# A change to a kernel

A Trainium2 kernel in raw Bass. Each change is traced through the code before it is run; then its result is given, and at the end why.

## The inputs

From the reference program:

~~~python
kernel_name = 'mk_decoder_preln_d2_seqx_r4_f83c89'
~~~

The reference program's inputs, by name, type and shape:

~~~text
x: float32 [16, 256, 256]
ctx_1024: float32 [16, 77, 256]
L0_attn_Wq_w: float32 [256, 256]
L0_attn_Wq_b: float32 [256]
L0_attn_Wk_w: float32 [256, 256]
L0_attn_Wk_b: float32 [256]
L0_attn_Wv_w: float32 [256, 256]
L0_attn_Wv_b: float32 [256]
L0_attn_convq_w: float32 [256, 256, 3]
L0_attn_convq_b: float32 [256]
L0_attn_convk_w: float32 [256, 256, 3]
L0_attn_convk_b: float32 [256]
L0_attn_qproj_w: float32 [256, 512]
L0_attn_qproj_b: float32 [256]
L0_attn_kproj_w: float32 [256, 512]
L0_attn_kproj_b: float32 [256]
L0_attn_tau1_w: float32 [512, 1, 3]
L0_attn_tau1_b: float32 [512]
L0_attn_tau2_w: float32 [16, 512, 1]
L0_attn_tau2_b: float32 [16]
L0_attn_del1_w: float32 [512, 1, 3]
L0_attn_del1_b: float32 [512]
L0_attn_del2_w: float32 [16, 512, 1]
L0_attn_del2_b: float32 [16]
L0_attn_out_w: float32 [256, 256]
L0_attn_out_b: float32 [256]
L0_xattn_Wq: float32 [256, 256]
L0_xattn_bq: float32 [256]
L0_xattn_Wk: float32 [256, 256]
L0_xattn_bk: float32 [256]
L0_xattn_Wv: float32 [256, 256]
L0_xattn_bv: float32 [256]
L0_xattn_Wp: float32 [256, 256]
L0_xattn_bp: float32 [256]
L0_ffn_W_router: float32 [8, 256]
L0_ffn_b_router: float32 [8]
L0_ffn_experts_inter: float32 [8, 256, 1024]
L0_ffn_experts_out: float32 [8, 1024, 256]
L1_attn_Wq: float32 [256, 256]
L1_attn_Wk: float32 [256, 256]
L1_attn_Wv: float32 [256, 256]
L1_attn_Wo: float32 [256, 256]
L1_xattn_w_cq: float32 [256]
L1_xattn_b_cq: float32 []
L1_xattn_w_c: float32 [256]
L1_xattn_b_c: float32 []
L1_xattn_w_q: float32 [256]
L1_xattn_b_q: float32 []
L1_xattn_W_l: float32 [256, 1024]
L1_xattn_b_l: float32 [256]
L1_ffn_gate_query: float32 [16, 256]
L1_ffn_log_temp: float32 []
L1_ffn_w1: float32 [16, 256, 1024]
L1_ffn_b1: float32 [16, 1024]
L1_ffn_w2: float32 [16, 1024, 256]
L1_ffn_b2: float32 [16, 256]
~~~

## The kernel

This version passes the check below. Parts that the changes do not touch are left out, as marked.

~~~python
from contextlib import ExitStack
import numpy as np
import concourse.bass as bass
from concourse import mybir
F32 = mybir.dt.float32
F16 = mybir.dt.float16
BF16 = mybir.dt.bfloat16
U32 = mybir.dt.uint32
ALU = mybir.AluOpType
ACT = mybir.ActivationFunctionType
AX = mybir.AxisListType
P = 128
B, S, D = 16, 256, 256
NT = S // P
TILES = B * NT
KT = D // P
H, DH = 16, 16
HP = H // 2
CTX = 77
# ... lines 20 to 42 left out
    def step(self, ins):
        ins.then_inc(self.sem, 1)
        self.n += 1
        return self.n
    def wait(self, n=None):
        n = self.n if n is None else n
        if n:
            self.eng.wait_ge(self.sem, n)
# ... lines 51 to 54 left out
def settle(eng, sig):
    eng.sem_inc(sig["settled"], 1)
# ... lines 57 to 63 left out
        self.before, self.now = before, now
        self.after = None if now is None else now + 1
# ... lines 66 to 79 left out
def stagger(eng, twins, front, half):
# ... lines 81 to 84 left out
    first, second, last = (Turn(n, n + 1) for n in (0, 1, B // 2 - 1))
# ... lines 86 to 92 left out
def stagger_ahead(eng, twins, front, half):
# ... lines 94 to 97 left out
    first, second, last = (Turn(n, n + 1) for n in (0, 1, B // 2 - 1))
# ... lines 99 to 106 left out
def value(eng, v):
    return v if isinstance(v, int) else eng.snap(v)
def split_product(pe, out, left, right, first, last):
    for n, (a, b) in enumerate(((0, 0), (0, 1), (1, 0))):
        mm = pe.matmul(out, left[a], right[b], start=first and n == 0, stop=last and n == 2)
    return mm
def tiles(t, n=NT):
    return t.rearrange("p (n w) -> p n w", n=n)
def const_table():
# ... lines 116 to 123 left out
    heads = (i[:, None] // DH == np.arange(8)[None, :])
# ... lines 125 to 149 left out
BIAS_AT, BIAS_COLS = columns([
# ... lines 151 to 159 left out
WB_AT, WB_COLS = columns([
# ... lines 161 to 163 left out
def attention_weights(nc, mem, dram):
    with ExitStack() as ctx:
        sig = Signals(nc, ctx)
# ... lines 167 to 171 left out
        left = ctx.enter_context(nc.sbuf_tensor("fold_left", [P, 2 * D], F32))
        banks = mem.banks
        first = WB_AT["x_q"][0]
        def w(name):
            a, z = WA_AT[name]
            return raw[:, a:z]
# ... lines 178 to 182 left out
        def part(fold, half, tap):
            return fold[:, (half * TAPS + tap) * D:(half * TAPS + tap + 1) * D]
        with nc.Block() as block:
# ... lines 186 to 253 left out
            def _(dve):
# ... lines 255 to 281 left out
                for s, (side, fold, bias) in enumerate(sides):
                    for k in range(TAPS):
                        for jh in range(KT):
                            high, low = (part(f, jh, k) for f in fold)
# ... lines 286 to 299 left out
                both, parts, here = mem.bias[:, 0:2 * D], mem.bias_parts[:, :], mem.const("ident")
# ... lines 301 to 334 left out
STACK = 64
# ... lines 336 to 353 left out
        sig = Signals(nc, ctx)
# ... lines 355 to 403 left out
def first_attention(nc, mem):
    with ExitStack() as ctx:
        sig = Signals(nc, ctx)
        folds = [[t[:, :].rearrange("p (h k o) -> p h k o", h=KT, k=TAPS) for t in parts]
                 for parts in (mem.fold_q, mem.fold_k)]
        w_v, w_o = [tiles(t[:, :], KT) for t in mem.w_v], tiles(mem.w("a_out"), KT)
        w_td = mem.w("a_td").rearrange("p (s c h) -> p s c h", s=2, c=4)
        dwc, dwb = COL_AT["dw"][0], COL_AT["dw_b"][0]
        def heads(a):
            return a.rearrange("p (h d) -> p h d", d=DH)
# ... lines 414 to 417 left out
        o_t = ctx.enter_context(nc.sbuf_tensor("a_o_t", [P, 4 * S], F32))
        taps = [ctx.enter_context(nc.sbuf_tensor(f"a_tap{k}", [P, 2 * S], F32)) for k in range(2)]
        twins = []
        for p in range(2):
            def sb(name, cols, dt=F32):
                return ctx.enter_context(nc.sbuf_tensor(f"a_{name}{p}", [P, cols], dt))
# ... lines 424 to 453 left out
        with nc.Block() as block:
            @block.tensor
            def _(pe):
                def bias(out, n):
                    return pe.matmul(out, mem.ones[:, :], mem.bias_parts[:, n * D:(n + 1) * D], start=False, stop=True)
# ... lines 459 to 473 left out
                def project_qk(u, i, n):
                    side, t, part = n // 4, n // 2 % 2, n % 2
# ... lines 476 to 513 left out
                def rows(u, i, s, before):
# ... lines 515 to 522 left out
                    for c2 in range(2):
                        for p in range(2):
                            part = slice(STACK * p, STACK * (p + 1))
# ... lines 526 to 533 left out
                def columns_of_scores(u, i, w, j, w_before, c):
# ... lines 535 to 544 left out
                    for kt in range(NT):
                        for p in range(2):
                            part = slice(STACK * p, STACK * (p + 1))
# ... lines 548 to 578 left out
                def output(u, i):
                    pe.wait_ge(u["on_t_copied"], i.now)
                    for t in range(NT):
                        for h in range(KT):
                            pe.matmul(u.high[:, t * D:(t + 1) * D], u.on_t_v[:, h, t * P:(t + 1) * P],
                                      w_o[:, h, :], start=h == 0, stop=False)
                        mm = bias(u.high[:, t * D:(t + 1) * D], 1)
                    mm.then_inc(u["out_made"], 1)
# ... lines 587 to 653 left out
                last = stagger_ahead(pe, twins, front, half)
# ... lines 655 to 658 left out
            def _(act):
                def norm(u, i):
                    act.wait_ge(u["td_made"], i.before)
                    for t in range(NT):
                        col = bass.ds((i.before * 2 + u.p) * NT + t, 1)
                        ins = act.activation(tiles(u.xn[:, :])[:, t, :],
                                             mem.x[:, bass.ds((i.before * 2 + u.p) * W2 + t * D, D)], ACT.Identity,
                                             bias=mem.shift[:, col], scale=mem.rstd[:, col])
                    ins.then_inc(u["xn_ready"], 1)
                def copy_v(u, i):
                    act.wait_ge(u["v_made"], i.now)
                    act.wait_ge(u["weighed"], i.count(4, 0))
                    act.activation(u.v_v[:, :, :, 0:DH], u.high.rearrange("p (t h d) -> p t h d", t=NT, d=DH),
                                   ACT.Copy).then_inc(u["v_ready"], 1)
                def copy_weighed(u, i, g):
                    act.wait_ge(u["weighed"], i.count(4, g + 1))
                    act.activation(u.o_t_v[:, g, :], u.o_bank[g % 2][:, 0:S], ACT.Copy).then_inc(u[f"o_t_ready{g}"], 1)
                def pad_x(u, i):
# ... lines 677 to 679 left out
                    act.activation(u.xp[:, :, 1:S + 1], tiles(other(u).low, KT), ACT.Copy).then_inc(u["x_pad_ready"], 1)
                    act.wait_ge(u["x_pad_ready"], i.now)
                    act.activation(u.x_parts[0][:, :, 1:S + 1], u.xp[:, :, 1:S + 1], ACT.Copy).then_inc(u["x_high"], 1)
# ... lines 683 to 685 left out
                def copy_td_parts(u, i):
                    act.wait_ge(u["td_parts_made"], i.now)
                    act.activation(u.td_parts[:, :], u.low, ACT.Copy).then_inc(u["td_parts_ready"], 1)
# ... lines 689 to 697 left out
                def copy_turned_keys(u, i):
                    act.wait_ge(u["k_t_made1"], i.now)
                    act.activation(u.kt_v[:, :, P:2 * P], fp16_bank(u.low), ACT.Copy).then_inc(u["k_t_ready1"], 1)
                def copy_again(u, i):
                    act.wait_ge(u["q_again_made0"], i.now)
                    act.activation(u.qt_v[:, :, 0:P], fp16_bank(u.high), ACT.Copy).then_inc(u["q_again_ready0"], 1)
# ... lines 704 to 710 left out
                def copy_o(u, i):
                    act.wait_ge(u["on_transposed"], i.now)
                    act.activation(on_t[:, :], u.low, ACT.Copy).then_inc(u["on_t_copied"], 1)
# ... lines 714 to 747 left out
                last = stagger_ahead(act, twins, front, half)
# ... lines 749 to 796 left out
            def _(dve):
                order = Order(dve, sig["dve_step"])
                def low_x(u, i):
                    dve.wait_ge(u["x_high"], i.now)
                    dve.wait_ge(u["v_made"], i.before)
                    dve.tensor_tensor(u.x_parts[1][:, :, 1:S + 1], u.xp[:, :, 1:S + 1], u.x_parts[0][:, :, 1:S + 1],
                                      ALU.subtract).then_inc(u["x_parts_ready"], 1)
# ... lines 804 to 831 left out
                def stack_keys(u, i):
# ... lines 833 to 838 left out
                    dve.tensor_tensor(kd[:, :, :, C_DELTA + 1], deltas, kd[:, :, :, C_DELTA],
                                      ALU.subtract).then_inc(u["k_stack_ready"], 1)
                def stack_queries(u, i):
                    dve.wait_ge(u["q_hi"], i.now)
                    dve.memset(u.qst[:, :, C_MAX:C_MAX + 2], 0.0)
                    dve.tensor_tensor(u.qst[:, :, 2 * DH:3 * DH], heads(u.qs[:, :]), u.qst[:, :, 0:DH],
                                      ALU.subtract).then_inc(u["q_stack_ready"], 1)
# ... lines 846 to 849 left out
                def copy_keys(u, i):
                    dve.wait_ge(u["k_t_made0"], i.now)
                    dve.tensor_copy(u.kt_v[:, :, 0:P], fp16_bank(u.high)).then_inc(u["k_t_ready0"], 1)
                def maximum(u, i, s):
# ... lines 854 to 856 left out
                    dve.tensor_reduce(u.nm[:, at:at + 4].rearrange("q (c p) -> q p c", p=2),
                                      u.rows_pair[s % 2].rearrange("q (p c k) -> q p c k", p=2, c=2), AX.X, ALU.max,
                                      negate=True).then_inc(u["max_taken"], 1)
                def stack_maxima(u, i):
# ... lines 861 to 863 left out
                    dve.tensor_tensor(u.qst[:, :, C_MAX + 1], u.nm[:, :], u.qst[:, :, C_MAX],
                                      ALU.subtract).then_inc(u["neg_max_ready"], 1)
                def copy_again(u, i):
                    dve.wait_ge(u["q_again_made1"], i.now)
                    dve.tensor_copy(u.qt_v[:, :, P:2 * P], fp16_bank(u.low)).then_inc(u["q_again_ready1"], 1)
                def take_weighed(u, i, g):
                    dve.wait_ge(u["weighed"], i.count(4, g + 1))
                    dve.tensor_copy(u.o_t_v[:, g, :], u.o_bank[g % 2][:, 0:S]).then_inc(u[f"o_t_ready{g}"], 1)
                def divide(u, i):
                    divide_by_sums(dve, u, i.now, order, u.ring_bank, u.rec, u.on)
                def update(u, i):
                    residual_add(dve, sig, mem, i.before * 2 + u.p, i.now, u["out_made"], u.high, None, order, None
                                 ).then_inc(u["x_updated"], 1)
                def front(w, j, v):
                    for u in twins:
                        low_x(u, j)
# ... lines 880 to 889 left out
                def half(u, i, w, j, w_before, v):
# ... lines 891 to 911 left out
                    if v:
                        low_x(u, v)
# ... lines 914 to 919 left out
                last = stagger_ahead(dve, twins, front, half)
                divide(twins[1], last)
                update(twins[1], last)
def divide_by_sums(dve, u, now, order, o_bank, rec, on, floor=None):
    for t in range(NT):
# ... lines 925 to 934 left out
        ins = dve.tensor_tensor(tiles(on[:, :])[:, t, :].rearrange("p (h d) -> p h d", d=DH), o[:, :, 0:DH],
                                r.unsqueeze(2).to_broadcast([P, H, DH]), ALU.mult)
    ins.then_inc(u["on_ready"], 1)
def cross_attention(nc, mem, dram):
# ... lines 939 to 945 stand in the diff
        bias_rows = mem.bias[:, rows_at:rows_at + 4 * D]
        bias_parts, ones = (ctx.enter_context(nc.sbuf_tensor("b_" + n, [P, w], BF16))
                            for n, w in (("bias_parts", 4 * D), ("ones", P)))
        thirds = [ctx.enter_context(nc.sbuf_tensor(f"b_third{k}", [P, 4 * D], BF16)) for k in range(3)]
        left = ctx.enter_context(nc.sbuf_tensor("b_left", [P, 4 * D], F32))
        twins = []
        for p in range(2):
            def sb(name, cols, dt=F32):
                return ctx.enter_context(nc.sbuf_tensor(f"b_{name}{p}", [P, cols], dt))
# ... lines 955 to 965 stand in the diff
        with nc.Block() as block:
            @block.sync
# ... lines 968 to 1001 stand in the diff
                    for h in range(KT):
                        mm = pe.matmul(u.bank[3][:, h * NX:(h + 1) * NX], u.k[0:CTX, h * P:(h + 1) * P],
                                       u.v_v[0:CTX, h, :], start=True, stop=True)
                    mm.then_inc(u["kv_made"], 1)
                def turn_e(u, i):
                    pe.wait_ge(u["e_ready"], i.now)
                    transpose_entry(pe, mem, u.bank[0], u.e[:, :]).then_inc(u["e_transposed"], 1)
                def weigh(u, i):
                    pe.wait_ge(u["e_t_ready"], i.now)
                    pe.wait_ge(u["kv_ready"], i.now)
                    for t in range(NT):
                        for h in range(KT):
                            mm = pe.matmul(u.weigh_bank[t][:, h, :], u.et_v[:, h, t * P:(t + 1) * P],
                                           u.kv_v[:, h, :], start=True, stop=True)
                    mm.then_inc(u["weighed"], 1)
                def turn_o(u, i):
# ... lines 1018 to 1053 stand in the diff
                act.preload_act_table(ACT.Exp)
                def norm(u, i):
                    act.wait_ge(u["xn_transposed"], i.before)
                    for t in range(NT):
                        col = bass.ds(i.before * 2 * NT + (u.p * NT + t), 1)
                        ins = act.activation(tiles(u.xn[:, :])[:, t, :],
                                             mem.x[:, bass.ds(i.before * 2 * W2 + (u.p * W2 + t * D), D)], ACT.Identity,
                                             bias=mem.shift[:, col], scale=mem.rstd[:, col])
# ... lines 1062 to 1068 stand in the diff
                    act.activation(u.v_v[0:CTX, :, 0:P], tiles(u.bank[0][0:CTX, D:2 * D], KT), ACT.Copy
                                   ).then_inc(u["v_ready"], 1)
                def exp_keys(u, i):
                    act.wait_ge(u["k_shifted"], i.now)
                    act.activation(u.k[0:CTX, :], u.k[0:CTX, :], ACT.Exp).then_inc(u["k_exp"], 1)
                def exp_queries(u, i):
                    act.wait_ge(u["q_shifted"], i.now)
                    act.activation(u.e[:, :], u.e[:, :], ACT.Exp).then_inc(u["e_ready"], 1)
                def copy_e(u, i):
                    act.wait_ge(u["e_transposed"], i.now)
# ... lines 1079 to 1103 stand in the diff
            def _(pool):
                pool.memset(ones[:, :], 1.0).then_inc(sig["ones_made"], 1)
                def soft_queries(u, i):
                    def blocks(a):
                        return a.rearrange("p (b a d) -> p b a d", b=NT * KT, d=DH)
                    pool.wait_ge(u["rec_ready"], i.now)
                    settle(pool, sig)
                    rec = u.rec[:, :].rearrange("p (b r) -> p b r", b=NT * KT)[:, :, 8:16]
# ... lines 1112 to 1121 stand in the diff
                order = Order(dve, sig["dve_step"])
                def split_bias(a, z):
                    here = mem.const("ident")
                    one, two, three = (t[:, a:z] for t in thirds)
                    rows, rest, parts = bias_rows[:, a:z], left[:, a:z], bias_parts[:, a:z]
                    order.step(dve.tensor_copy(one, rows))
                    order.wait()
                    order.step(dve.tensor_tensor(rest, rows, one, ALU.subtract))
# ... lines 1130 to 1132 left out
                    dve.tensor_tensor(three, rest, two, ALU.subtract)
                    order.step(dve.tensor_scalar(parts, one, here[:, 0:1], None, ALU.mult))
                    for k, third in ((1, two), (2, three)):
                        order.wait()
                        ins = dve.scalar_tensor_tensor(out=parts, in0=third, scalar=here[:, k:k + 1], in1=parts,
                                                       op0=ALU.mult, op1=ALU.add)
# ... lines 1139 to 1149 stand in the diff
                def scale_keys(u, i):
                    k = heads(u.k[0:CTX, :])
                    dve.wait_ge(u["k_exp"], i.now)
                    order.step(dve.tensor_reduce(u.ksum[0:CTX, :], k, AX.X, ALU.add))
                    order.wait()
                    order.step(dve.reciprocal(u.ksum[0:CTX, :], u.ksum[0:CTX, :]))
# ... lines 1156 to 1165 stand in the diff
                def mask(u, i):
                    dve.wait_ge(u["kv_made"], i.now)
# ... lines 1168 to 1173 stand in the diff
                        ins = dve.reciprocal(u.rec_v[:, t], u.weigh_bank[t][:, :, P:NW])
                    ins.then_inc(u["rec_ready"], 1)
                    dve.wait_ge(u["rec_ready"], i.now)
                    for t in range(NT):
                        ins = dve.tensor_tensor(
                            u.o[:, t * D:(t + 1) * D].rearrange("p (h a d) -> p h a d", h=KT, d=DH),
                            u.weigh_bank[t][:, :, 0:P].rearrange("p h (a d) -> p h a d", d=DH),
                            u.rec_v[:, t, :, 0:8].unsqueeze(3).to_broadcast([P, KT, 8, DH]), ALU.mult)
                    ins.then_inc(u["o_made"], 1)
                def add_queries(u, i):
                    dve.wait_ge(u["o_made"], i.now)
                    dve.wait_ge(u["qn_ready"], i.now)
                    dve.tensor_tensor(u.o[:, :], u.o[:, :], u.qn[:, :], ALU.add).then_inc(u["o_ready"], 1)
                def add_output(u, i):
                    dve.wait_ge(u["out_made"], i.now)
                    xb = mem.x[:, bass.ds(value(dve, i.before * 2 + u.p) * W2, W2)]
                    dve.tensor_tensor(xb, xb, u.bank[2], ALU.add).then_inc(u["x_added"], 1)
                def statistics(u, i):
                    dve.wait_ge(u["x_added"], i.now)
                    for t in range(NT):
                        at = value(dve, i.before * 2 + u.p) * NT + t
                        dve.bn_stats(mem.stats[:, bass.ds(at * 6, 6)], mem.x[:, bass.ds(at * D, D)])
                def front(w, j, v):
                    split_bias(0, 3 * D)
                    for u in twins:
# ... lines 1199 to 1218 stand in the diff
                    statistics(u, i)
                    if w:
                        order.restart()
                stagger_ahead(dve, twins, front, half)
def routed_experts(nc, mem, dram):
    with ExitStack() as ctx:
        token = ctx.enter_context(nc.sbuf_tensor("c_token", [P, E0 * CAP0 // P], U32))
# ... lines 1226 to 1232 left out
class EntryLogits:
    R = 4
    def __init__(self, nc, mem, dram, name, xn, ctx, weights, experts, stored):
        def sb(n, cols):
            return ctx.enter_context(nc.sbuf_tensor(f"{name}_{n}", [P, cols], F32))
        self.mem, self.dram, self.experts, self.stored = mem, dram, experts, stored
        self.sig = Signals(nc, ctx)
        self.xn = xn
        self.xn_t = [[sb(f"xn_t{g}{p}", KT * S) for p in range(self.R)] for g in range(2)]
# ... lines 1242 to 1248 left out
    def tensor(self, pe):
        sig, bank = self.sig, self.mem.banks
        def turn(g):
            for p in range(self.R):
                pe.wait_ge(sig["xn_ready"], g * self.R + p + 1)
                if g:
                    pe.wait_ge(sig["xn_t_ready"], (g - 1) * self.R + p + 1)
                transpose_entry(pe, self.mem, bank[p], self.xn[g * self.R + p][:, :]).then_inc(sig["turned"], 1)
        def multiply(g):
            pe.wait_ge(sig["w_ready"], 1)
            pe.wait_ge(sig["xn_t_ready"], (g + 1) * self.R)
            if g >= 2:
                pe.wait_ge(sig["by_expert_ready"], g - 1)
            for h in range(KT):
                for p in range(self.R):
                    mm = pe.matmul(bank[4 + g % 2][32 * p:32 * p + 32, 0:S], self.w[:, h * 32:(h + 1) * 32],
                                   tiles(self.xn_t[g % 2][p][:, :], KT)[:, h, :], start=h == 0, stop=h == KT - 1,
# ... lines 1266 to 1283 left out
    def scalar(self, act):
        sig = self.sig
        for b in range(B):
# ... lines 1287 to 1290 left out
            act.activation(self.xn_t[g % 2][p][:, :], self.mem.banks[p], ACT.Copy).then_inc(sig["xn_t_ready"], 1)
    def vector(self, dve, finish):
        sig, mem, bank = self.sig, self.mem, self.mem.banks
# ... lines 1294 to 1340 left out
def choose_experts(nc, mem, logits, token, stored):
    with ExitStack() as ctx:
        sig = Signals(nc, ctx)
        NE = TILES * E0
        def sb(name, cols):
            return ctx.enter_context(nc.sbuf_tensor("c_" + name, [P, cols], F32))
# ... lines 1347 to 1357 left out
        bank = mem.banks
# ... lines 1359 to 1366 left out
        with nc.Block() as block:
# ... lines 1368 to 1387 left out
            def _(dve):
# ... lines 1389 to 1393 left out
                dve.tensor_tensor(v(w), v(logits), wide(red), ALU.subtract).then_inc(sig["shifted"], 1)
# ... lines 1395 to 1459 left out
def expert_blocks(nc, mem, dram, token):
# ... lines 1461 to 1463 left out
    with ExitStack() as ctx:
        sig = Signals(nc, ctx)
        def sb(name, cols, dt=F32):
            return ctx.enter_context(nc.sbuf_tensor("c_" + name, [P, cols], dt))
# ... lines 1468 to 1470 left out
        w2 = [[sb(f"w2{s}{p}", IT * D, F16) for s in ("hi", "lo")] for p in range(2)]
# ... lines 1472 to 1475 left out
        bank = mem.banks
        w1_v, xt_v = ([tiles(t[:, :], KT) for t in parts] for parts in (w1, xt))
        hid_v = [tiles(t[:, :], IT) for t in hid]
        w2_v = [[tiles(t[:, :], IT) for t in parts] for parts in w2]
        with nc.Block() as block:
# ... lines 1481 to 1526 left out
            def _(act):
                act.preload_act_table(ACT.Relu)
                def split_w1(e):
                    act.wait_ge(sig["w1_loaded"], e.count(16, 16))
                    act.activation(w1[0][:, :], raw1[:, :], ACT.Copy).then_inc(sig["w1_hi"], 1)
                def split_w2(p, e):
                    act.wait_ge(sig["w2_loaded"], e.count(16, 16))
                    act.activation(w2[p][0][:, :], raw2[:, :], ACT.Copy).then_inc(sig["w2_hi"], 1)
# ... lines 1535 to 1558 left out
            def _(dve):
                def low_w1(e):
                    dve.wait_ge(sig["w1_hi"], e.now)
                    dve.tensor_tensor(w1[1][:, :], raw1[:, :], w1[0][:, :], ALU.subtract).then_inc(sig["w1_split"], 1)
# ... lines 1563 to 1622 left out
def linear_attention(nc, mem, dram):
    with ExitStack() as ctx:
        sig = Signals(nc, ctx)
        QK = 2 * D
        w_qkv, w_o = (tiles(mem.w(n), KT) for n in ("c_qkv", "c_out"))
        def heads(a):
            return a.rearrange("p (h d) -> p h d", d=DH)
# ... lines 1630 to 1635 left out
        twins = []
        for p in range(2):
            def sb(name, cols, dt=F32):
                return ctx.enter_context(nc.sbuf_tensor(f"d_{name}{p}", [P, cols], dt))
# ... lines 1640 to 1652 left out
            u.kv = sb("kv", KT * 2 * P)
            u.o_t = sb("o_t", NT * 4 * P)
# ... lines 1655 to 1665 left out
        with nc.Block() as block:
            @block.tensor
            def _(pe):
# ... lines 1669 to 1707 left out
                def product(u, s, p, c):
                    t, f = divmod(s, 2)
                    part = slice(STACK * p, STACK * (p + 1))
# ... lines 1711 to 1760 left out
                def output(u, i):
                    pe.wait_ge(u["on_t_copied"], i.now)
                    for t in range(NT):
                        for h in range(KT):
                            mm = pe.matmul(u.high[:, t * D:(t + 1) * D], u.ont_v[:, h, t * P:(t + 1) * P],
                                           w_o[:, h, :], start=h == 0, stop=h == KT - 1)
                    mm.then_inc(u["out_made"], 1)
# ... lines 1768 to 1814 left out
            def _(act):
# ... lines 1816 to 1821 left out
                def norm(u, i):
                    act.wait_ge(u["norm_ready"], i.now)
                    for t in range(NT):
                        ins = act.activation(tiles(u.xn[:, :])[:, t, :],
                                             mem.x[:, bass.ds((i.before * 2 + u.p) * W2 + t * D, D)], ACT.Identity,
                                             bias=u.shift[:, t:t + 1], scale=u.rstd[:, t:t + 1])
                    ins.then_inc(u["xn_ready"], 1)
                def copy_x(u, i):
                    act.wait_ge(u["xn_transposed"], i.now)
                    act.wait_ge(u["v_made"], i.before)
                    act.activation(u.xn_t[:, :], u.low, ACT.Copy).then_inc(u["xn_t_ready"], 1)
                def copy_v(u, i):
                    act.wait_ge(u["v_made"], i.now)
                    act.wait_ge(u["weighed"], i.count(4, 0))
                    act.activation(u.v_v[:, :, :, 0:DH], u.high.rearrange("p (t h d) -> p t h d", t=NT, d=DH),
                                   ACT.Copy).then_inc(u["v_ready"], 1)
# ... lines 1838 to 1866 left out
                def copy_o(u, i):
                    act.wait_ge(u["on_transposed"], i.now)
                    act.activation(u.on_t[:, :], u.low, ACT.Copy).then_inc(u["on_t_copied"], 1)
# ... lines 1870 to 2089 left out
def coattention(nc, mem, dram):
    with ExitStack() as ctx:
        sig = Signals(nc, ctx)
# ... lines 2093 to 2096 left out
        twins = []
        for p in range(2):
            def sb(name, cols, dt=F32):
                return ctx.enter_context(nc.sbuf_tensor(f"e_{name}{p}", [P, cols], dt))
            u = Twin(sig, p)
            u.bank = mem.banks[4 * p:4 * p + 4]
            u.c_t, u.c_n, u.sim_w = sb("c_t", KT * CTX), sb("c_n", D), sb("sim_w", KT * CTX)
# ... lines 2104 to 2118 left out
        with nc.Block() as block:
# ... lines 2120 to 2130 left out
            def _(pe):
                def product(u, q, i, t, k):
# ... lines 2133 to 2140 left out
                    for h in range(KT):
                        left = (u.cq_v[q], u.cc_v[q], u.xt_v[q])[k][:, h, tok]
                        right = (w_l[:, 1, h, :], w_l[:, 2, h, :], u.we_v[q][:, h, :])[k]
# ... lines 2144 to 2207 left out
                last = in_parities(pe, pair)
# ... lines 2209 to 2211 left out
            def _(act):
                act.preload_act_table(ACT.Exp)
                def norm(q, i, done):
                    for u in twins:
                        act.wait_ge(u["q2c_made"], done)
                        for t in range(NT):
                            col = bass.ds(i.before * 2 * NT + (u.p * NT + t), 1)
                            ins = act.activation(tiles(u.xn[q][:, :])[:, t, :],
                                                 mem.x[:, bass.ds(i.before * 2 * W2 + (u.p * W2 + t * D), D)], ACT.Identity,
                                                 bias=mem.shift[:, col], scale=mem.rstd[:, col])
# ... lines 2222 to 2263 left out
            def _(dve):
# ... lines 2265 to 2331 left out
                last = in_parities(dve, pair)
                for u in twins:
                    update(u, last)
GROUPS, EB = 2, B // 2
def sinkhorn_experts(nc, mem, dram, out):
    with ExitStack() as ctx:
        def sb(name, cols, dt=F32, c=ctx):
            return c.enter_context(nc.sbuf_tensor("f_" + name, [P, cols], dt))
        rows = sb("rows", E1 * EB, U32)
# ... lines 2341 to 2352 left out
        sig = Signals(nc, ctx)
# ... lines 2354 to 2378 left out
def sinkhorn(nc, mem, logits, affinity):
    STEPS, N = 6, EB * NT
    with ExitStack() as ctx:
        sig = Signals(nc, ctx)
        def sb(name, cols):
            return [ctx.enter_context(nc.sbuf_tensor(f"f_{name}{g}", [P, cols], F32)) for g in range(GROUPS)]
# ... lines 2385 to 2467 left out
def choose_tokens(nc, mem, affinity, rows, gates, stored):
    with ExitStack() as ctx:
        sig = Signals(nc, ctx)
        def sb(name, cols, dt=F32):
            return ctx.enter_context(nc.sbuf_tensor("f_" + name, [P, cols], dt))
        best, where = sb("best", GROUPS * CAP1), sb("where", GROUPS * CAP1, U32)
        token, left = sb("token", GROUPS * CAP1), sb("left", GROUPS * S)
        bank = mem.banks
# ... lines 2476 to 2515 left out
def gated_experts(nc, mem, dram, out, rows, gates):
# ... lines 2517 to 2519 left out
    with ExitStack() as ctx:
        sig = Signals(nc, ctx)
        def sb(name, cols, dt=F32):
            return ctx.enter_context(nc.sbuf_tensor("f_" + name, [P, cols], dt))
        raw1, raw2 = sb("raw1", KT * F1), sb("raw2", IT * D)
        w1 = [sb("w1" + s, KT * F1, F16) for s in ("hi", "lo")]
        w2 = [[sb(f"w2{s}{p}", IT * D, F16) for s in ("hi", "lo")] for p in range(2)]
# ... lines 2527 to 2533 left out
        bank = mem.banks
        w1_v, xt_v = ([tiles(t[:, :], KT) for t in parts] for parts in (w1, xt))
        hid_v = [tiles(t[:, :], IT) for t in hid]
        w2_v = [[tiles(t[:, :], IT) for t in parts] for parts in w2]
        with nc.Block() as block:
# ... lines 2539 to 2589 left out
            def _(act):
# ... lines 2591 to 2601 left out
                def expert(p, e, more):
                    act.wait_ge(sig["y_made"], e.count(CT, 0))
                    act.wait_ge(sig["w1_loaded"], e.count(32, 32))
                    for n in range(NH):
                        it, c = divmod(n, 2)
                        src, bias = bank[2 * c + it % 2], b1[p][:, it:it + 1]
# ... lines 2608 to 2702 left out
        def sb(name, cols, dt=F32):
            return ctx.enter_context(nc.sbuf_tensor(name, [P, cols], dt))
# ... lines 2705 to 2709 left out
        self.bias = sb("bias", BIAS_COLS)
        self.wb = sb("wb", WB_COLS)
        self.ident16 = sb("ident16", P, F16)
        self.sig = Signals(nc, ctx)
# ... lines 2714 to 2717 left out
        def sb(name, cols, dt=F32):
            return ctx.enter_context(nc.sbuf_tensor(name, [P, cols], dt))
        self.fold_q, self.fold_k = ([sb(f"fold_{s}{part}", KT * TAPS * D, F16) for part in ("hi", "lo")] for s in "qk")
        self.w_v = [sb("w_v" + part, KT * D, F16) for part in ("hi", "lo")]
        self.x_parts = [[sb(f"x_{part}{p}", KT * (S + 2), F16) for part in ("hi", "lo")] for p in range(2)]
        self.bias_q, self.bias_k = sb("bias_q", W2), sb("bias_k", W2)
        self.bias_parts, self.ones = sb("bias_parts", 2 * D, BF16), sb("ones", P, BF16)
        self.x_pad = [sb(f"x_pad{p}", KT * (S + 2)) for p in range(2)]
    def stacks(self, nc, ctx):
        def sb(name, cols, dt=F32):
            return ctx.enter_context(nc.sbuf_tensor(name, [P, cols], dt))
# ... lines 2729 to 2739 left out
    def w(self, name):
        a, z = WB_AT[name]
        return self.wb[:, a:z]
def decoder(nc, dram, out):
    with ExitStack() as ctx:
        mem = Memory(nc, ctx)
# ... lines 2746 to 2776 left out
    wa, wb = {}, {}
# ... lines 2778 to 2798 left out
    rows = {
        "a_v": i["L0_attn_Wv_b"], "a_out": i["L0_attn_out_b"], "a_q": i["L0_attn_qproj_b"],
        "a_k": i["L0_attn_kproj_b"], "a_td": np.concatenate([i["L0_attn_tau2_b"], i["L0_attn_del2_b"]]),
        "x_q": i["L0_xattn_bq"], "x_kv": np.concatenate([i["L0_xattn_bk"], i["L0_xattn_bv"]]),
        "x_out": i["L0_xattn_bp"], "router": i["L0_ffn_b_router"], "l_b": i["L1_xattn_b_l"],
        "l_s": np.stack([i["L1_xattn_b_cq"], i["L1_xattn_b_c"], i["L1_xattn_b_q"]]),
# ... lines 2805 to 2839 left out
~~~

## The check

Each version is built for the chip and then run in the instruction-level simulator with its race detector on. The run must end, and the outputs must be finite and agree with the reference within bounds. A version can fail by a data race, a semaphore race, a deadlock, NaN or inf, wrong values, a read of memory that it has not written, or a refusal by the build. The simulator fills memory that was never written with NaN and refuses most reads of bytes that still belong to an earlier tile.

## Change 1, to the kernel above

~~~diff
--- before.py
+++ after.py
@@ -939,7 +939,10 @@
     with ExitStack() as ctx:
         sig = Signals(nc, ctx)
         NX, NW = P + 8, P + 16
-        w_q, w_kv, w_o = (tiles(mem.w(n), KT) for n in ("x_q", "x_kv", "x_out"))
+        w_at, w_end = WB_AT["x_q"][0], WB_AT["x_out"][1]
+        w_parts = [ctx.enter_context(nc.sbuf_tensor(f"b_w_{part}", [P, w_end - w_at], F16)) for part in ("hi", "lo")]
+        w_q, w_kv, w_o = ([tiles(t[:, WB_AT[n][0] - w_at:WB_AT[n][1] - w_at], KT) for t in w_parts]
+                          for n in ("x_q", "x_kv", "x_out"))
         def heads(a):
             return a.rearrange("p (h d) -> p h d", d=DH)
         rows_at = BIAS_AT["x_q"][0]
@@ -955,11 +958,13 @@
             u = Twin(sig, p)
             u.bank = mem.banks[4 * p:4 * p + 4]
             u.xn, u.e, u.qn, u.o = sb("xn", W2), sb("e", W2), sb("qn", W2), sb("o", W2)
-            u.xn_t, u.e_t, u.o_t, u.c_t = sb("xn_t", KT * S), sb("e_t", KT * S), sb("o_t", KT * S), sb("c_t", KT * CTX)
+            u.e_t, u.c_t = sb("e_t", KT * S), sb("c_t", KT * CTX)
+            u.xn_t, u.o_t, u.c_parts = ([sb(f"{n}_{part}", KT * w, F16) for part in ("hi", "lo")]
+                                        for n, w in (("xn_t", S), ("o_t", S), ("c", CTX)))
             u.k, u.v, u.kv = sb("k", D), sb("v", KT * NX), sb("kv", KT * NW)
             u.kpeak, u.ksum, u.qpeak, u.rec = sb("kpeak", H), sb("ksum", H), sb("qpeak", NT * H), sb("rec", 2 * NT * H)
-            u.c_v, u.v_v, u.kv_v, u.xt_v, u.et_v, u.ot_v = (tiles(t[:, :], KT)
-                                                            for t in (u.c_t, u.v, u.kv, u.xn_t, u.e_t, u.o_t))
+            u.v_v, u.kv_v, u.et_v = (tiles(t[:, :], KT) for t in (u.v, u.kv, u.e_t))
+            u.c_v, u.xt_v, u.ot_v = ([tiles(t[:, :], KT) for t in parts] for parts in (u.c_parts, u.xn_t, u.o_t))
             u.weigh_bank = [tiles(b[:, 0:KT * NW], KT) for b in (u.bank[3], u.bank[0])]
             u.rec_v = u.rec[:, :].rearrange("p (t h r) -> p t h r", t=NT, h=KT)
             twins.append(u)
@@ -968,34 +973,48 @@
             def _(sp):
                 with sp.Fori(0, B // 2) as i:
                     for u in twins:
-                        sp.wait_ge(u["kv_projected"], i)
+                        sp.wait_ge(u["ctx_split"], i)
                         sp.dma_start(u.c_t[:, :], dram["ctx_t"][bass.ds((i * 2 + u.p) * P, P), :]
                                      ).then_inc(u["ctx_loaded"], 16)
             @block.tensor
             def _(pe):
                 def bias(out, name, rows=P):
                     a, z = (x - rows_at for x in BIAS_AT[name])
-                    return pe.matmul(out, ones[:, 0:rows], bias_parts[:, a:z], start=False, stop=True)
+                    return pe.matmul(out, ones[:, 0:rows], bias_parts[:, a:z], start=False, stop=name == "x_kv")
                 def turn_x(u, i):
                     pe.wait_ge(u["xn_ready"], i.now)
-                    pe.wait_ge(u["o_t_ready"], i.before)
+                    pe.wait_ge(u["o_low_ready"], i.before)
                     transpose_entry(pe, mem, u.bank[1], u.xn[:, :]).then_inc(u["xn_transposed"], 1)
                 def project_kv(u, i):
-                    pe.wait_ge(u["ctx_loaded"], value(pe, i.now * 16))
+                    pe.wait_ge(u["ctx_split"], i.now)
                     pe.wait_ge(u["o_made"], i.before)
                     out = u.bank[0][0:CTX, :]
                     for h in range(KT):
-                        pe.matmul(out, u.c_v[:, h, :], w_kv[:, h, :], start=h == 0, stop=False)
+                        split_product(pe, out, [c[:, h, :] for c in u.c_v], [w[:, h, :] for w in w_kv], h == 0, False)
                     bias(out, "x_kv", CTX).then_inc(u["kv_projected"], 1)
+                def high_then_low(out, left, right, name, high, low):
+                    a, z = (x - rows_at for x in BIAS_AT[name])
+                    high()
+                    pe.matmul(out.rearrange("p (t d) -> p t d", d=D), ones[:, 0:P],
+                              bias_parts[:, a:z].unsqueeze(1).to_broadcast([bias_parts.shape[0], NT, D]), start=True, stop=False)
+                    for t in range(NT):
+                        for h in range(KT):
+                            for k in range(2):
+                                pe.matmul(out[:, t * D:(t + 1) * D], left[0][:, h, t * P:(t + 1) * P], right[k][:, h, :],
+                                          start=False, stop=False)
+                    low()
+                    for t in range(NT):
+                        for h in range(KT):
+                            mm = pe.matmul(out[:, t * D:(t + 1) * D], left[1][:, h, t * P:(t + 1) * P], right[0][:, h, :],
+                                           start=False, stop=t == NT - 1 and h == KT - 1)
+                    return mm
                 def project_q(u, i):
-                    pe.wait_ge(u["xn_t_ready"], i.now)
-                    pe.wait_ge(u["x_added"], i.before)
-                    for t in range(NT):
-                        out = u.bank[2][:, t * D:(t + 1) * D]
-                        for h in range(KT):
-                            pe.matmul(out, u.xt_v[:, h, t * P:(t + 1) * P], w_q[:, h, :], start=h == 0, stop=False)
-                        mm = bias(out, "x_q")
-                    mm.then_inc(u["q_projected"], 1)
+                    def high():
+                        pe.wait_ge(u["xn_high_ready"], i.now)
+                        pe.wait_ge(u["x_added"], i.before)
+                    def low():
+                        pe.wait_ge(u["xn_low_ready"], i.now)
+                    high_then_low(u.bank[2], u.xt_v, w_q, "x_q", high, low).then_inc(u["q_projected"], 1)
                 def keys_by_values(u, i):
                     pe.wait_ge(u["k_ready"], i.now)
                     pe.wait_ge(u["v_ready"], i.now)
@@ -1005,6 +1024,7 @@
                     mm.then_inc(u["kv_made"], 1)
                 def turn_e(u, i):
                     pe.wait_ge(u["e_ready"], i.now)
+                    pe.wait_ge(u["v_ready"], i.now)
                     transpose_entry(pe, mem, u.bank[0], u.e[:, :]).then_inc(u["e_transposed"], 1)
                 def weigh(u, i):
                     pe.wait_ge(u["e_t_ready"], i.now)
@@ -1018,36 +1038,34 @@
                     pe.wait_ge(u["o_ready"], i.now)
                     transpose_entry(pe, mem, u.bank[1], u.o[:, :]).then_inc(u["o_transposed"], 1)
                 def output(u, i):
-                    pe.wait_ge(u["o_t_ready"], i.now)
-                    for t in range(NT):
-                        out = u.bank[2][:, t * D:(t + 1) * D]
-                        for h in range(KT):
-                            pe.matmul(out, u.ot_v[:, h, t * P:(t + 1) * P], w_o[:, h, :], start=h == 0, stop=False)
-                        mm = bias(out, "x_out")
-                    mm.then_inc(u["out_made"], 1)
+                    def high():
+                        pe.wait_ge(u["o_high_ready"], i.now)
+                    def low():
+                        pe.wait_ge(u["o_low_ready"], i.now)
+                    high_then_low(u.bank[2], u.ot_v, w_o, "x_out", high, low).then_inc(u["out_made"], 1)
                 def front(w, j, v):
                     turn_x(w, j)
                     pe.wait_ge(sig["ones_made"], 1)
                     pe.wait_ge(sig["bias_split"], 1)
+                    pe.wait_ge(sig["w_low"], 2)
+                    project_q(w, j)
                     project_kv(w, j)
-                    project_q(w, j)
+                    turn_e(w, j)
                     keys_by_values(w, j)
-                    turn_e(w, j)
                     pe.wait_ge(sig["bias_split"], 2)
+                    pe.wait_ge(sig["w_low"], 3)
                 def half(u, i, w, j, w_before, v):
                     if w:
                         turn_x(w, j)
                     weigh(u, i)
                     if w:
+                        project_q(w, j)
                         project_kv(w, j)
-                        project_q(w, j)
                     turn_o(u, i)
-                    if w:
+                    output(u, i)
+                    if w:
+                        turn_e(w, j)
                         keys_by_values(w, j)
-                    output(u, i)
-                    if w:
-                        turn_e(w, j)
-                pe.wait_ge(mem.sig["later_weights"], 16)
                 stagger_ahead(pe, twins, front, half)
             @block.scalar
             def _(act):
@@ -1062,7 +1080,7 @@
                     ins.then_inc(u["xn_ready"], 1)
                 def copy_x(u, i):
                     act.wait_ge(u["xn_transposed"], i.now)
-                    act.activation(u.xn_t[:, :], u.bank[1], ACT.Copy).then_inc(u["xn_t_ready"], 1)
+                    act.activation(u.xn_t[0][:, :], u.bank[1], ACT.Copy).then_inc(u["xn_high_ready"], 1)
                 def copy_v(u, i):
                     act.wait_ge(u["kv_projected"], i.now)
                     act.wait_ge(u["kv_made"], i.before)
@@ -1079,25 +1097,34 @@
                     act.activation(u.e_t[:, :], u.bank[0], ACT.Copy).then_inc(u["e_t_ready"], 1)
                 def copy_o(u, i):
                     act.wait_ge(u["o_transposed"], i.now)
-                    act.activation(u.o_t[:, :], u.bank[1], ACT.Copy).then_inc(u["o_t_ready"], 1)
+                    act.wait_ge(u["out_made"], i.before)
+                    act.activation(u.o_t[0][:, :], u.bank[1], ACT.Copy).then_inc(u["o_high_ready"], 1)
+                def high_weights(first, last):
+                    a, z = WB_AT[first][0], WB_AT[last][1]
+                    act.activation(w_parts[0][:, a - w_at:z - w_at], mem.wb[:, a:z], ACT.Copy).then_inc(sig["w_high"], 1)
                 def front(w, j, v):
                     norm(w, j)
+                    act.wait_ge(mem.sig["later_weights"], 16)
+                    high_weights("x_q", "x_q")
+                    copy_x(w, j)
+                    high_weights("x_kv", "x_kv")
                     norm(twins[1], j)
-                    copy_x(w, j)
+                    high_weights("x_out", "x_out")
+                    exp_queries(w, j)
                     exp_keys(w, j)
                     copy_v(w, j)
-                    exp_queries(w, j)
                     copy_e(w, j)
                 def half(u, i, w, j, w_before, v):
+                    if w:
+                        copy_x(w, j)
+                    copy_o(u, i)
+                    if w:
+                        exp_queries(w, j)
+                        exp_keys(w, j)
+                        copy_v(w, j)
                     if v:
                         norm(u, v)
                     if w:
-                        copy_x(w, j)
-                        exp_keys(w, j)
-                        copy_v(w, j)
-                    copy_o(u, i)
-                    if w:
-                        exp_queries(w, j)
                         copy_e(w, j)
                 stagger_ahead(act, twins, front, half)
             @block.gpsimd
@@ -1112,10 +1139,30 @@
                     pool.tensor_tensor(blocks(u.qn[:, :]), blocks(u.e[:, :]),
                                        rec.unsqueeze(3).to_broadcast([P, NT * KT, 8, DH]), ALU.mult
                                        ).then_inc(u["qn_ready"], 1)
+                def low_weights(first, last, n):
+                    a, z = WB_AT[first][0], WB_AT[last][1]
+                    pool.wait_ge(sig["w_high"], n)
+                    pool.tensor_tensor(w_parts[1][:, a - w_at:z - w_at], mem.wb[:, a:z], w_parts[0][:, a - w_at:z - w_at],
+                                       ALU.subtract).then_inc(sig["w_low"], 1)
+                def split_context(u, i):
+                    pool.wait_ge(u["ctx_loaded"], value(pool, i.now * 16))
+                    pool.wait_ge(u["kv_projected"], i.before)
+                    settle(pool, sig)
+                    pool.tensor_copy(u.c_parts[0][:, :], u.c_t[:, :]).then_inc(u["ctx_high"], 1)
+                    pool.wait_ge(u["ctx_high"], i.now)
+                    settle(pool, sig)
+                    pool.tensor_tensor(u.c_parts[1][:, :], u.c_t[:, :], u.c_parts[0][:, :], ALU.subtract
+                                       ).then_inc(u["ctx_split"], 1)
                 def front(w, j, v):
-                    pass
+                    split_context(w, j)
+                    low_weights("x_q", "x_q", 1)
+                    low_weights("x_kv", "x_kv", 2)
+                    split_context(twins[1], j)
+                    low_weights("x_out", "x_out", 3)
                 def half(u, i, w, j, w_before, v):
                     soft_queries(u, i)
+                    if v:
+                        split_context(u, v)
                 stagger_ahead(pool, twins, front, half)
             @block.vector
             def _(dve):
@@ -1139,11 +1186,13 @@
                         if k == 1:
                             order.step(ins)
                     ins.then_inc(sig["bias_split"], 1)
+                def key_peaks(u, i):
+                    dve.wait_ge(u["kv_projected"], i.now)
+                    dve.tensor_reduce(u.kpeak[0:CTX, :], heads(u.bank[0][0:CTX, 0:D]), AX.X, ALU.max
+                                      ).then_inc(u["k_peak"], 1)
                 def shift_keys(u, i):
-                    dve.wait_ge(u["kv_projected"], i.now)
                     k = heads(u.bank[0][0:CTX, 0:D])
-                    order.step(dve.tensor_reduce(u.kpeak[0:CTX, :], k, AX.X, ALU.max))
-                    order.wait()
+                    dve.wait_ge(u["k_peak"], i.now)
                     dve.wait_ge(u["kv_made"], i.before)
                     dve.tensor_tensor(heads(u.k[0:CTX, :]), k, u.kpeak[0:CTX, :].unsqueeze(2).to_broadcast([CTX, H, DH]),
                                       ALU.subtract).then_inc(u["k_shifted"], 1)
@@ -1156,10 +1205,11 @@
                     order.wait()
                     dve.tensor_tensor(k, k, u.ksum[0:CTX, :].unsqueeze(2).to_broadcast([CTX, H, DH]), ALU.mult
                                       ).then_inc(u["k_ready"], 1)
+                def query_peaks(u, i):
+                    dve.wait_ge(u["q_projected"], i.now)
+                    dve.tensor_reduce(u.qpeak[:, :], heads(u.bank[2]), AX.X, ALU.max).then_inc(u["q_peak"], 1)
                 def shift_queries(u, i):
-                    dve.wait_ge(u["q_projected"], i.now)
-                    order.step(dve.tensor_reduce(u.qpeak[:, :], heads(u.bank[2]), AX.X, ALU.max))
-                    order.wait()
+                    dve.wait_ge(u["q_peak"], i.now)
                     dve.tensor_tensor(heads(u.e[:, :]), heads(u.bank[2]),
                                       u.qpeak[:, :].unsqueeze(2).to_broadcast([P, NT * H, DH]), ALU.subtract
                                       ).then_inc(u["q_shifted"], 1)
@@ -1168,6 +1218,14 @@
                     dve.tensor_tensor(u.kv_v[:, :, 0:NX], tiles(u.bank[3][:, 0:KT * NX], KT),
                                       mem.const("head_block").unsqueeze(1).to_broadcast([P, KT, NX]), ALU.mult
                                       ).then_inc(u["kv_ready"], 1)
+                def low_x(u, i):
+                    dve.wait_ge(u["xn_high_ready"], i.now)
+                    dve.tensor_tensor(u.xn_t[1][:, :], u.bank[1], u.xn_t[0][:, :], ALU.subtract
+                                      ).then_inc(u["xn_low_ready"], 1)
+                def low_o(u, i):
+                    dve.wait_ge(u["o_high_ready"], i.now)
+                    dve.tensor_tensor(u.o_t[1][:, :], u.bank[1], u.o_t[0][:, :], ALU.subtract
+                                      ).then_inc(u["o_low_ready"], 1)
                 def divide(u, i):
                     dve.wait_ge(u["weighed"], i.now)
                     for t in range(NT):
@@ -1199,20 +1257,29 @@
                         dve.memset(u.v_v[:, :, P:NX], 1.0)
                         dve.tensor_copy(u.kv_v[:, :, NX:NW],
                                         mem.const("head_block")[:, P:NX].unsqueeze(1).to_broadcast([P, KT, 8]))
+                    low_x(w, j)
+                    query_peaks(w, j)
+                    key_peaks(w, j)
+                    shift_queries(w, j)
                     shift_keys(w, j)
                     scale_keys(w, j)
                     split_bias(3 * D, 4 * D)
-                    shift_queries(w, j)
                     mask(w, j)
                     order.restart()
                 def half(u, i, w, j, w_before, v):
+                    if w:
+                        low_x(w, j)
                     divide(u, i)
                     if w:
+                        query_peaks(w, j)
+                    add_queries(u, i)
+                    if w:
+                        key_peaks(w, j)
+                        shift_queries(w, j)
                         shift_keys(w, j)
-                    add_queries(u, i)
+                    low_o(u, i)
                     if w:
                         scale_keys(w, j)
-                        shift_queries(w, j)
                     add_output(u, i)
                     if w:
                         mask(w, j)
~~~

### Trace

1. Hunks in diff order.
- Weights: `w_parts` hi/lo F16 replace the F32 views of `mem.wb` as `w_q, w_kv, w_o`.
- Twins: `xn_t`, `o_t` and new `c_parts` become F16 pairs.
- SP: the `c_t` reload waits on `ctx_split`, formerly `kv_projected`.
- PE: `high_then_low` on bank[2], `split_product` on bank[0], a new `v_ready` wait in `turn_e`, a new order in `front` and `half`, and `later_weights` dropped.
- ACT: `high_weights`, `copy_x` and `copy_o` write high halves, `norm` and the rest are reordered, and `later_weights` arrives here.
- Pool: `low_weights` and `split_context`.
- DVE: peaks separated with `k_peak` and `q_peak`, `low_x` and `low_o` added, order changed.

2. Weights: who writes them before PE reads? ACT waits `mem.sig["later_weights"], 16` before the first `high_weights`. Pool waits `w_high` 1, 2, 3, each made by one copy in the order x_q, x_kv, x_out. PE waits `sig["w_low"], 2` before `project_q` and 3 before any `half`. The first use of `w_o` is `output` in the first half, so both parts are present. The WB column list is left out; the slices use the same `w_at` offset throughout.

3. Shapes. x_q has 512 columns viewed as [P,2,256]; x_kv has 1024 viewed as [P,2,512]. The kv output is bank[0][0:77, 0:512], one full bank. Left is [128,77] F16 and right [128,512] F16, both 2-byte types. `bias` now serves only x_kv and still gives `stop=True` there. Growth, if the three weights are adjacent, is 2×2048×2 = 8192 bytes plus 2×616 for `c_parts`; `xn_t` and `o_t` keep 2048 bytes each as pairs. This is small.

4. Accumulation in bank[2]. Does one start over the whole bank followed by half-width products lose a sum? The bias product is [P,2,256], 512 columns, `start=True`, and sets every bit. The following 8 products per pass over `left[0]` and 4 over `left[1]` all have `start=False` and add. No other matmul targets that twin's bank[2] until the group ends. The single stop at t=1, h=1 is harmless to the data: by the Trainium skill's page on PSUM, `last_mm` acts like flag 0. `ones` times `bias_parts` supplies the bias once to each half, so the products are hi·hi, hi·lo and lo·hi plus bias.

5. Bank[1]. `copy_x` reads it on ACT, then `low_x` waits `xn_high_ready`, so the two reads do not overlap. `low_x` has one PSUM input and one SBUF input, writing SBUF F16, legal for DVE. `turn_o` overwrites bank[1] after `o_ready`, which follows `q_projected`, which needed `xn_low_ready`. `turn_x` of the next turn waits `o_low_ready, i.before`, and `low_o` itself follows `o_high_ready`. Both readers are covered.

6. Bank[0], the tightest spot: `turn_e` now runs before `keys_by_values`, so does `k_ready` no longer guard the DVE read in `shift_keys`? `turn_e` waits `e_ready` and `v_ready`. DVE issues `shift_queries` before `shift_keys`, so `e_ready` alone would leave the keys unread. On ACT, however, both `front` and `half` run `exp_keys` before `copy_v`, and `exp_keys` waits `k_shifted`. Thus `v_ready` implies `shift_keys` ended, and with it the key-peak read. The same order keeps ACT's `copy_v` from reading bank[0] beside DVE, a pairing the PSUM page counts as a collision even for two reads. Closed.

7. `project_kv` of the next turn writes bank[0] after `o_made, i.before`, when `divide` has read both weigh banks. The same wait precedes `keys_by_values` into bank[3] on PE.

8. Overwrites of the SBUF pairs. `copy_x` for turn 2 follows `xn_transposed` 2; that `turn_x` waited `o_low_ready` 1, whose chain contains `q_projected` 1. `copy_o` waits `out_made, i.before`, and `low_o` follows it. `c_parts` is rewritten after `kv_projected, i.before`. `c_t` is reloaded after `ctx_split` reaches i, which is raised by the second Pool instruction; the first was waited through `ctx_high`. That wait also meets the Trainium skill's GPSIMD warning that consecutive Pool instructions are no barrier.

9. Small reductions. `key_peaks` to `shift_keys` waits `k_peak`; `query_peaks` to `shift_queries` waits `q_peak`. So no same-engine stale read remains. `shift_queries` rewrites `e` after DVE's own `add_queries` for that twin had waited `qn_ready`, so Pool has finished reading it; PE's transpose was finished before `weighed`. `order` now counts only `scale_keys` in a half; reciprocal's step is followed by `order.wait()`, so `restart` meets no pending increment. The body of `restart` is left out.

10. Deadlock, first trip. PE: `turn_x`, then waits `w_low` 2. ACT needs only the weights and `xn_transposed` 1 to reach `w_high` 2; `copy_x` lies between, and its transpose has been issued. Pool needs `ctx_loaded` 16, whose load waits for 0. `project_q` gets `xn_low_ready` from DVE after `split_bias`; `project_kv` gets `ctx_split` 1. ACT then `exp_queries`, `exp_keys`, `copy_v`; PE `turn_e`, `keys_by_values`; DVE `scale_keys` gives `k_ready`, then `bias_split` 2, and `mask` meets `kv_made`. It drains.

11. Middle half. PE: `turn_x(w)`, `weigh(u)`, `project_q(w)`, `project_kv(w)`, `turn_o(u)`, `output(u)`, `turn_e(w)`, `keys_by_values(w)`. DVE reaches `add_queries(u)` after `query_peaks(w)`, which `project_q(w)` feeds earlier in PE order. `low_o(u)` stands behind `shift_keys(w)`, needing `kv_projected(w)` and the old `kv_made`, both available. ACT's `copy_o` is second. `output` therefore ends, `scale_keys` precedes `add_output`, and `mask` follows `keys_by_values`. `x_added` needed by `project_q(w)` came in the previous half. Pool's `split_context(u, v)` uses the `kv_projected` already made for u, and it precedes the half in which u is the projected twin.

12. Last half, w and v absent: `weigh`, `turn_o`, `output` on PE; `copy_o` on ACT; `divide`, `add_queries`, `low_o`, `add_output`, `statistics` on DVE; `soft_queries` on Pool. Each wait has its maker. SP makes 8 loads per twin and Pool splits 8, one in or before the front and seven under `v`.

13. `low_weights` lacks the `settle` that `split_context` has. It waits on `w_high` directly before the read, in the front where the counts are plain integers, and ACT raises that semaphore on completion of the copy. The kernel prints `settle` as only the increment of `settled`; the printed wait orders the data.

14. Forecast: no fault survives. The riskiest new access is `turn_e` writing bank[0] ahead of `keys_by_values`; it is closed by `pe.wait_ge(u["v_ready"], i.now)` together with `exp_keys` before `copy_v`. Residual doubt lies with the single stop in bank[2] and with left-out helpers.

Verdict before the run: it passes the check (chance of passing: 83 in 100).

### Result

The version passed the check.

## Why change 1 passed

A near version failed with a data race:

~~~text
PsumBankConflict: PSUM bank conflict (core 0): Activation READ(bank0) and the earlier DVE READ(bank0) both use PSUM bank 0, partitions 0-31, and nothing orders them: the earlier instruction is DVE instruction #732 and engine Activation is only synchronized with DVE instructions through #730.
Prior Instruction I-4435 : DVE TensorReduce wait:S[kv_projected_0_145]>=1 out=[dt.float32@b_kpeak0_set:[[16, 77], [1, 16]]] in=[dt.float32@bank0_set:[[1024, 77], [16, 16], [1, 16]]] op=AluOpType.max axis=AxisListType.X  update:S[k_peak_0_195]++1
[cut]
~~~

From that version to this one:

~~~diff
--- before.py
+++ after.py
@@ -1025,4 +1025,5 @@
                 def turn_e(u, i):
                     pe.wait_ge(u["e_ready"], i.now)
+                    pe.wait_ge(u["v_ready"], i.now)
                     transpose_entry(pe, mem, u.bank[0], u.e[:, :]).then_inc(u["e_transposed"], 1)
                 def weigh(u, i):
@@ -1110,7 +1111,7 @@
                     norm(twins[1], j)
                     high_weights("x_out", "x_out")
+                    exp_queries(w, j)
+                    exp_keys(w, j)
                     copy_v(w, j)
-                    exp_keys(w, j)
-                    exp_queries(w, j)
                     copy_e(w, j)
                 def half(u, i, w, j, w_before, v):
@@ -1119,7 +1120,7 @@
                     copy_o(u, i)
                     if w:
+                        exp_queries(w, j)
+                        exp_keys(w, j)
                         copy_v(w, j)
-                        exp_keys(w, j)
-                        exp_queries(w, j)
                     if v:
                         norm(u, v)
~~~

The weakest place was twin bank[0], the keys-and-values product. DVE reads its key half twice, in `key_peaks` and `shift_keys`; ACT reads its value half in `copy_v`; then PE overwrites it in `turn_e`. `copy_v` itself waits only `kv_projected` and the old `kv_made`, neither of which covers the DVE reads of this turn. They are covered by queue order: `exp_keys` stands before `copy_v`, and its `act.wait_ge(u["k_shifted"], i.now)` is met only after `shift_keys`, which itself waits `k_peak`. `turn_e` then takes `pe.wait_ge(u["v_ready"], i.now)`, so all three reads precede the overwrite.

The near version ran `copy_v` before `exp_keys`. Its message names a DVE TensorReduce waiting `kv_projected_0` >= 1 and raising `k_peak_0`: `key_peaks` of the first turn. The ACT reader is not named, likely `copy_v`. ACT was synchronized only through #730, likely `low_x`, two instructions before #732 in the DVE front (`low_x`, `query_peaks`, `key_peaks`) and reached through PE.

The new `v_ready` wait belongs to the reorder: with `exp_queries` moved first, `e_ready` no longer implies that `copy_v` and `exp_keys` ran. That hazard without the wait was not run. The deciding rule is in the message and in the PSUM page: two engines' reads of one bank and quadrant conflict.

The trace in hindsight. The forecast was right. Step 6 decided it: it noticed that `e_ready` alone no longer guards bank[0] and that `exp_keys` before `copy_v` separates the ACT and DVE reads, the very pair in the near version's message. The counts hold: 2048 columns × 2 bytes × 2 parts = 8192; 154 × 2 × 2 = 616 per twin; 8 products over `left[0]` and 4 over `left[1]`. Steps 2 and 3 rest partly on the left-out weight columns, step 9 on the left-out body of `restart`, step 13 on the purpose of `settle`, of which the kernel prints only the increment of `settled`, and steps 10 to 12 on the left-out `stagger_ahead`. The pass settles for the checker the doubts about the single stop in bank[2] and the missing `settle` in `low_weights`. It settles nothing about the chip.

To carry over. When reordering moves work on a PSUM bank and quadrant shared by two reading engines, check that the later reader is ordered after the other's last read, reads against reads included, and that the next writer's wait still implies every reader after the reorder.
